# A change to a kernel

A Trainium2 kernel in raw Bass. Each change is traced through the code before it is run; then its result is given, and at the end why.

## The inputs

From the reference program:

~~~python
kernel_name = 'mk_adj_resnorm_d2_adj_r2_b9aadf'
_drawn_inputs = setup_inputs
def setup_inputs(seed: int=0):
    np.random.seed(seed)
    _w = jnp.asarray
    def _rec_inputs():
        import jax
        import jax.numpy as jnp
        _gk = jax.random.key(seed)
        x = 7.22e-05 + 1 * jax.random.normal(jax.random.fold_in(_gk, 1), (16, 512, 256), jnp.float32)
        _a = jax.random.bernoulli(jax.random.fold_in(_gk, 2), 0.00390625, (16, 512, 512))
        _a = jnp.logical_or(_a, jnp.swapaxes(_a, -1, -2))
        _a = jnp.logical_or(_a, jnp.eye(512, dtype=bool))
        _af = _a.astype(jnp.float32)
        _af = _af * jax.random.uniform(jax.random.fold_in(_gk, 3), (16, 512, 512), jnp.float32, 0.05, 1)
        adj = _af
        return (x, adj)
    x, adj = _rec_inputs()
    def _L0_gnn_setup():
        import jax, jax.numpy as jnp
        import numpy as np
        key = jax.random.key(seed)
        k1, k2, k3 = jax.random.split(key, 3)
        B, N, F, D = (8, 1024, 256, 256)
        x = jax.random.normal(k1, (B, N, F), dtype=jnp.float32)
        a = jax.random.uniform(k2, (B, N, N), dtype=jnp.float32)
        kernel = jax.random.normal(k3, (F, D), dtype=jnp.float32) * (1.0 / np.sqrt(F))
        return {'x': x, 'a': a, 'kernel': kernel}
    _L0_gnn_all = _L0_gnn_setup()
    _L0_gnn_in = {k: v for k, v in _L0_gnn_all.items() if k in ('kernel',)}
    del _L0_gnn_all
    def _L1_gnn_setup():
        import jax, jax.numpy as jnp
        import numpy as np
        B, N, D = (8, 1024, 256)
        key = jax.random.key(seed)
        ks = jax.random.split(key, 8)
        scale = 0.5 / np.sqrt(D)
        x = jax.random.normal(ks[0], (B, N, D), dtype=jnp.float32)
        adj = jax.random.uniform(ks[1], (B, N, N), dtype=jnp.float32)
        Wq_w = jax.random.normal(ks[2], (D, D), dtype=jnp.float32) * scale
        Wk_w = jax.random.normal(ks[3], (D, D), dtype=jnp.float32) * scale
        Wv_w = jax.random.normal(ks[4], (D, D), dtype=jnp.float32) * scale
        Wq_b = jnp.zeros((D,), dtype=jnp.float32)
        Wk_b = jnp.zeros((D,), dtype=jnp.float32)
        Wv_b = jnp.zeros((D,), dtype=jnp.float32)
        return {'x': x, 'adj': adj, 'Wq_w': Wq_w, 'Wq_b': Wq_b, 'Wk_w': Wk_w, 'Wk_b': Wk_b, 'Wv_w': Wv_w, 'Wv_b': Wv_b}
    _L1_gnn_all = _L1_gnn_setup()
    _L1_gnn_in = {k: v for k, v in _L1_gnn_all.items() if k in ('Wq_w', 'Wq_b', 'Wk_w', 'Wk_b', 'Wv_w', 'Wv_b')}
    del _L1_gnn_all
    return {'x': x, 'adj': adj, 'L0_gnn_kernel': _L0_gnn_in['kernel'], 'L1_gnn_Wq_w': _L1_gnn_in['Wq_w'], 'L1_gnn_Wq_b': _L1_gnn_in['Wq_b'], 'L1_gnn_Wk_w': _L1_gnn_in['Wk_w'], 'L1_gnn_Wk_b': _L1_gnn_in['Wk_b'], 'L1_gnn_Wv_w': _L1_gnn_in['Wv_w'], 'L1_gnn_Wv_b': _L1_gnn_in['Wv_b']}
def setup_inputs(seed=0):
    import zlib
    import numpy as np
    out = dict(_drawn_inputs(seed))
    spreads = {'L1_gnn_Wq_b': (0.0, 0.1), 'L1_gnn_Wk_b': (0.0, 0.1), 'L1_gnn_Wv_b': (0.0, 0.1)}
    factors = {}
    for name, (base, spread) in spreads.items():
        noise = np.random.default_rng([zlib.crc32(name.encode()), seed]).standard_normal(out[name].shape)
        drawn = base * np.exp(spread * noise) if base else spread * noise
        out[name] = jnp.asarray(drawn.astype(out[name].dtype))
    for name, factor in factors.items():
        out[name] = (out[name] * factor).astype(out[name].dtype)
    return out
~~~

## The kernel

This version passes the check below. Parts that the changes do not touch are left out, as marked.

~~~python
import concourse.bass as bass
from concourse import mybir
from contextlib import ExitStack
P = 128
GRAPHS = 16
NODES = 512
FEATURES = 256
BLOCKS = NODES // P
CHUNKS = FEATURES // P
HALF = NODES // 2
VCOLS = FEATURES + 2
BANK = 512
EPS = 1e-5
COPIES = 64
def build(nc, x, adj_t, w0, wq_bq, wk, wv_t, bq_rep, bk_rep, bv_rep, identity, out):
    f32, f32r = mybir.dt.float32, mybir.dt.float32r
    ALU, ACT, AX = mybir.AluOpType, mybir.ActivationFunctionType, mybir.AxisListType
    with ExitStack() as ctx:
        def sbuf(name, shape, dtype=f32):
            return ctx.enter_context(nc.sbuf_tensor(name, shape, dtype))
        def sem(name):
            return ctx.enter_context(nc.semaphore(name))
        adj = sbuf("adj", [P, 2, BLOCKS, NODES])
        xin = sbuf("xin", [P, 2, BLOCKS, FEATURES])
        adj_h = sbuf("adj_h", [P, BLOCKS, NODES], f32r)
        adj_l = sbuf("adj_l", [P, BLOCKS, NODES], f32r)
        x_h = sbuf("x_h", [P, BLOCKS, FEATURES], f32r)
        x_l = sbuf("x_l", [P, BLOCKS, FEATURES], f32r)
        warm = sbuf("warm", [P, HALF], f32r)
        t_h = sbuf("t_h", [P, CHUNKS, NODES], f32r)
        t_l = sbuf("t_l", [P, CHUNKS, NODES], f32r)
        r = sbuf("r", [P, BLOCKS, FEATURES])
        x1 = sbuf("x1", [P, BLOCKS, FEATURES])
        x1b = sbuf("x1b", [P, BLOCKS, FEATURES])
        x1t_h = sbuf("x1t_h", [P, CHUNKS, NODES], f32r)
        x1t_l = sbuf("x1t_l", [P, CHUNKS, NODES], f32r)
        y_h = sbuf("y_h", [P, CHUNKS, NODES], f32r)
        y_l = sbuf("y_l", [P, CHUNKS, NODES], f32r)
        v_h = sbuf("v_h", [P, BLOCKS, VCOLS], f32r)
        v_l = sbuf("v_l", [P, BLOCKS, VCOLS], f32r)
        c_key = sbuf("c_key", [P, BLOCKS])
        expo = sbuf("expo", [P, BLOCKS, NODES])
        wgt = sbuf("wgt", [P, BLOCKS, NODES])
        wgt_h = sbuf("wgt_h", [P, BLOCKS, NODES], f32r)
        wgt_l = sbuf("wgt_l", [P, BLOCKS, NODES], f32r)
        u = sbuf("u", [P, BLOCKS, FEATURES])
        yout = sbuf("yout", [P, 2, BLOCKS, FEATURES])
        x_abs = sbuf("x_abs", [P, BLOCKS, FEATURES])
        x_sum = sbuf("x_sum", [P, BLOCKS])
        neg_half = sbuf("neg_half", [P, BLOCKS])
        stats1 = sbuf("stats1", [P, BLOCKS, 6])
# ... lines 52 to 78 left out
        psum = ctx.enter_context(nc.psum_tensor("psum", [P, 8, BANK], f32))
        Y_BANK = [4, 5]
        V_BANK = [6, 7, 2, 3]
        S_BANK = [4, 5, 0, 1]
        O_BANK = [2, 3]
        Q_BANK = [4, 5, 6, 7]
        X1T_BANK = [2, 3]
        T_BANK = [0, 1]
        FOLD_BANK = [4, 5]
        BIAS_BANK = 6
        WARM_BANK = 7
        x_in = [sem("x_in0"), sem("x_in1")]
        x0_in = [sem(f"x0_in{k}") for k in range(BLOCKS)]
        adj_in = [[sem(f"adj_in{k}_{p}") for p in range(2)] for k in range(BLOCKS)]
        stored = [sem("stored0"), sem("stored1")]
        last_stored = [sem(f"last_stored{n}") for n in range(3)]
        w0_in, wk_in, wq_in, wv_in, bv_in, id_in = (
            sem(n) for n in ("w0_in", "wk_in", "wq_in", "wv_in", "bv_in", "id_in"))
        bk_in, bqr_in = sem("bk_in"), sem("bqr_in")
        warm_set, const_set, w0h_out, w0l_out = sem("warm_set"), sem("const_set"), sem("w0h_out"), sem("w0l_out")
        fold_mm, bias_mm, bias_out = sem("fold_mm"), sem("bias_mm"), sem("bias_out")
        wqkh_out, wqkl_out = sem("wqkh_out"), sem("wqkl_out")
        wvc_out, wvh_out, wvl_out = sem("wvc_out"), sem("wvh_out"), sem("wvl_out")
        x0h_out, x0l_out = sem("x0h_out"), sem("x0l_out")
        xh_out, xl_out = sem("xh_out"), sem("xl_out")
        adjh_out, adjl_out = sem("adjh_out"), sem("adjl_out")
        t_mm, th_out, tl_out = sem("t_mm"), sem("th_out"), sem("tl_out")
        o_mm, r_out = sem("o_mm"), sem("r_out")
        xsum_out = sem("xsum_out")
        mv1_out, var1_out = sem("mv1_out"), sem("var1_out")
# ... lines 109 to 114 left out
        c_out = sem("c_out")
        s_mm, exp_out = sem("s_mm"), sem("exp_out")
        wgt_out, wgth_out, wgtl_out = sem("wgt_out"), sem("wgth_out"), sem("wgtl_out")
        q_mm, rsum_out, u_out = sem("q_mm"), sem("rsum_out"), sem("u_out")
        mv2_out, var2_out, rstd2_out, shift2_out = sem("mv2_out"), sem("var2_out"), sem("rstd2_out"), sem("shift2_out")
        norm_out, norm_out_dve = sem("norm_out"), sem("norm_out_dve")
        def reach(engine, semaphore, i, m, each, nth):
            value = m * each + nth
            if isinstance(i, int):
                if i * each + value > 0:
                    engine.wait_ge(semaphore, i * each + value)
            else:
                engine.wait_ge(semaphore, i * each + value)
        def reach_dma(engine, by_parity, i, m, earlier=0):
            value = 16 * (m // 2 + 1 - earlier)
            if isinstance(i, int):
                if 8 * i + value > 0:
                    engine.wait_ge(by_parity[m % 2], 8 * i + value)
            else:
                engine.wait_ge(by_parity[m % 2], i * 8 + value)
        def exists(i, m):
            return not isinstance(i, int) or 0 <= i + m < GRAPHS
        def is_first(i, m):
            return isinstance(i, int) and i + m == 0
        def is_last(i, m):
            return isinstance(i, int) and i + m == GRAPHS - 1
        def each_turn(engine, turn):
            for b in range(-2, 2):
                turn(0, b)
            with engine.Fori(1, GRAPHS // 2 - 2) as pair:
                for m in range(2):
                    turn(pair * 2, m)
            for b in range(GRAPHS - 4, GRAPHS + 1):
                turn(0, b)
        def graph(dram, i, m):
            return dram[bass.ds(i + m, 1), :, :].rearrange("g p n -> (g p) n")
        def passes(high, low, moving_high, moving_low):
            return ((high, moving_high), (high, moving_low), (low, moving_high))
        def low_last(high, low, moving_high, moving_low):
            return ([(high, mv, c) for c in range(CHUNKS) for mv in (moving_high, moving_low)]
                    + [(low, moving_high, c) for c in range(CHUNKS)])
        block = ctx.enter_context(nc.Block())
        @block.sync
        def _(sp):
            def load_x(i, m):
                sp.dma_start(xin[:, m % 2].rearrange("p k f -> p (k f)"), graph(x, i, m)).then_inc(x_in[m % 2], 16)
            def store_last(part, blocks):
                cols = slice(blocks[0] * FEATURES, (blocks[-1] + 1) * FEATURES)
                sp.dma_start(out[GRAPHS - 1, :, cols],
                             yout[:, (GRAPHS - 1) % 2, blocks[0]:blocks[-1] + 1, :].rearrange("p k f -> p (k f)")
                             ).then_inc(last_stored[part], 16)
            def load_adj(i, m, k):
                sp.dma_start(adj[:, m % 2, k, :], graph(adj_t, i, m)[:, k * NODES:(k + 1) * NODES]
                             ).then_inc(adj_in[k][m % 2], 16)
            for k in range(BLOCKS):
                sp.dma_start(xin[:, 0, k, :], x[0, :, k * FEATURES:(k + 1) * FEATURES]).then_inc(x0_in[k], 16)
                load_adj(0, 0, k)
            for tile, dram, loaded in ((w0_f, w0, w0_in), (wk_f, wk, wk_in), (wq_f, wq_bq, wq_in)):
                sp.dma_start(tile[:, :, :].rearrange("p k f -> p (k f)"), dram).then_inc(loaded, 16)
            load_x(0, 1)
            sp.dma_start(bkr[:, :, :].rearrange("p k f -> p (k f)"), bk_rep).then_inc(bk_in, 16)
            sp.dma_start(bqr[:, :, :].rearrange("p k f -> p (k f)"), bq_rep).then_inc(bqr_in, 16)
            for k in range(BLOCKS):
                load_adj(0, 1, k)
            sp.dma_start(ident[:, :], identity).then_inc(id_in, 16)
            sp.dma_start(wv_f[:, :, :].rearrange("p k f -> p (k f)"), wv_t).then_inc(wv_in, 16)
            sp.dma_start(bv[:, :], bv_rep).then_inc(bv_in, 16)
            def turn(i, m):
                if exists(i, m) and exists(i, m + 2):
                    for k in range(BLOCKS):
                        reach(sp, wgt_out, i, m, 4, k + 1)
                        load_adj(i, m + 2, k)
                if exists(i, m - 1):
                    if is_last(i, m - 1):
                        for k in (2, 3):
                            sp.wait_ge(norm_out_dve, k - 1)
                            store_last(k - 1, (k,))
                    else:
                        reach(sp, norm_out, i, m - 1, 2, 2)
                        sp.dma_start(graph(out, i, m - 1), yout[:, (m - 1) % 2].rearrange("p k f -> p (k f)")
                                     ).then_inc(stored[(m - 1) % 2], 16)
                if exists(i, m + 1) and exists(i, m + 3):
                    reach(sp, r_out, i, m + 1, 2, 2)
                    load_x(i, m + 3)
                if is_last(i, m):
                    sp.wait_ge(norm_out, 2 * GRAPHS - 1)
                    store_last(0, (0, 1))
            each_turn(sp, turn)
            sp.wait_ge(stored[0], 16 * GRAPHS // 2)
            sp.wait_ge(stored[1], 16 * (GRAPHS // 2 - 1))
            for part in range(3):
                sp.wait_ge(last_stored[part], 16)
        @block.tensor
        def _(pe):
            def fold_weights():
                pe.wait_ge(wk_in, 16)
                pe.wait_ge(wq_in, 16)
                for c in range(CHUNKS):
                    for o in range(CHUNKS):
                        last = nc.tensor.matmul(psum[:, FOLD_BANK[c], 0:VCOLS], wk_f[:, o, c * P:(c + 1) * P],
                                                wq_f[:, o, :], start=(o == 0), stop=(o == CHUNKS - 1))
                last.then_inc(fold_mm, 1)
            def fold_biases():
                pe.wait_ge(bk_in, 16)
                pe.wait_ge(bqr_in, 16)
                for c in range(CHUNKS):
                    for o in range(CHUNKS):
                        nc.tensor.matmul(psum[:, BIAS_BANK, c * COPIES:(c + 1) * COPIES], wq_f[:, o, c * P:(c + 1) * P],
                                         bkr[:, o, :], start=(o == 0), stop=(o == CHUNKS - 1))
                for o in range(CHUNKS):
                    last = nc.tensor.matmul(psum[:, BIAS_BANK, CHUNKS * COPIES:(CHUNKS + 1) * COPIES], bqr[:, o, :],
                                            bkr[:, o, :], start=(o == 0), stop=(o == CHUNKS - 1))
                last.then_inc(bias_mm, 1)
            def make_y(i, m):
                def add_high(fo, c):
                    for w in (wqk_h, wqk_l):
                        nc.tensor.matmul(psum[:, Y_BANK[fo], :], w[:, c, fo * P:(fo + 1) * P], x1t_h[:, c, :],
                                         start=(c == 0 and w is wqk_h), stop=False)
                def add_low(fo, c):
                    return nc.tensor.matmul(psum[:, Y_BANK[fo], :], wqk_h[:, c, fo * P:(fo + 1) * P], x1t_l[:, c, :],
                                            start=False, stop=(c == CHUNKS - 1))
                reach(pe, u_out, i, m - 1, 4, 2)
# ... lines 237 to 248 left out
            def make_v(i, m):
                reach(pe, u_out, i, m - 1, 4, 4)
                for k in range(BLOCKS):
                    rows = slice(k * P, (k + 1) * P)
                    for n, (st, mv, c) in enumerate(low_last(x1t_h, x1t_l, wv_h, wv_l)):
                        last = nc.tensor.matmul(psum[:, V_BANK[k], 0:VCOLS], st[:, c, rows], mv[:, c, :],
                                                start=(n == 0), stop=(n == 3 * CHUNKS - 1))
                    if k % 2:
                        last.then_inc(v_mm, 1)
            def make_scores(i, m):
                reach(pe, yh_out, i, m, 2, 2)
                reach(pe, yl_out, i, m, 2, 2)
                for k in range(BLOCKS):
                    if k == 2 and exists(i, m + 1):
                        reach(pe, tl_out, i, m + 1, 2, 2)
                    rows = slice(k * P, (k + 1) * P)
                    for n, (st, mv, c) in enumerate(low_last(y_h, y_l, x1t_h, x1t_l)):
                        last = nc.tensor.matmul(psum[:, S_BANK[k], :], st[:, c, rows], mv[:, c, :],
                                                start=(n == 0), stop=(n == 3 * CHUNKS - 1))
                    last.then_inc(s_mm, 1)
            def add_to_t(f, k):
                cols = slice(f * P, (f + 1) * P)
                for n, (st, mv) in enumerate(passes(x_h, x_l, adj_h, adj_l)):
                    last = nc.tensor.matmul(psum[:, T_BANK[f], :], st[:, k, cols], mv[:, k, :],
                                            start=(k == 0 and n == 0), stop=(k == BLOCKS - 1 and n == 2))
                return last
            def make_first_t():
                for k in range(BLOCKS):
                    pe.wait_ge(x0h_out, k + 1)
                    pe.wait_ge(x0l_out, k + 1)
                    pe.wait_ge(adjh_out, k + 1)
                    pe.wait_ge(adjl_out, k + 1)
                    for f in range(CHUNKS):
                        last = add_to_t(f, k)
                        if k == BLOCKS - 1:
                            last.then_inc(t_mm, 1)
            def make_t(i, m, f):
                if f == 0:
                    reach(pe, xh_out, i, m, 1, 0)
                    reach(pe, xl_out, i, m, 1, 0)
                    reach(pe, exp_out, i, m - 2, 4, 4)
                for k in range(BLOCKS):
                    if f == 0:
                        reach(pe, adjh_out, i, m, 4, k + 1)
                        reach(pe, adjl_out, i, m, 4, k + 1)
                    last = add_to_t(f, k)
                last.then_inc(t_mm, 1)
# ... lines 296 to 323 left out
            def make_x1t(i, m, half):
                reach(pe, x1_out, i, m, 2, half + 1)
                for c in range(CHUNKS):
                    for k in (2 * half, 2 * half + 1):
                        if c == 0 and k % 2:
                            reach(pe, x1_out_act, i, m, 2, half + 1)
                        last = nc.tensor.transpose(psum[:, X1T_BANK[c], k * P:(k + 1) * P],
                                                   x1[:, k, c * P:(c + 1) * P], ident[:, :])
                    if half == 1:
                        last.then_inc(x1t_mm, 1)
            def keep_warm(products):
                for _ in range(products):
                    nc.tensor.matmul(psum[:, WARM_BANK, 0:HALF], warm[:, 0:P], warm[:, :], start=True, stop=True)
            pe.wait_ge(warm_set, 1)
            keep_warm(19)
            def turn(i, m):
                if exists(i, m):
                    if is_first(i, m):
                        pe.wait_ge(wqkh_out, 1)
                        pe.wait_ge(wqkl_out, 1)
                        pe.wait_ge(wvc_out, 1)
                        pe.wait_ge(bias_out, 1)
                    make_y(i, m)
                    if is_first(i, m):
                        pe.wait_ge(wvh_out, 1)
                        pe.wait_ge(wvl_out, 1)
                    make_v(i, m)
                    make_scores(i, m)
                if exists(i, m + 1):
                    if is_first(i, m + 1):
                        pe.wait_ge(w0h_out, 1)
                        pe.wait_ge(w0l_out, 1)
                    make_o(i, m + 1)
                    if is_first(i, m + 1):
                        fold_weights()
                        fold_biases()
                if is_last(i, m):
                    make_attention(i, m, range(BLOCKS), (0, 1))
                    make_attention(i, m, (0, 1), (2, 3))
                    make_attention(i, m, (2,), (2, 3))
                    make_attention(i, m, (3,), (2, 3))
                elif exists(i, m):
                    for q in range(3):
                        make_attention(i, m, (q,))
                    if exists(i, m + 2):
                        make_attention(i, m, (3,))
                if is_first(i, m + 2):
                    make_first_t()
                elif exists(i, m + 2):
                    make_t(i, m + 2, 0)
                if exists(i, m + 1):
                    if is_first(i, m + 1):
                        pe.wait_ge(id_in, 16)
                    make_x1t(i, m + 1, 0)
                    if exists(i, m) and not exists(i, m + 2):
                        make_attention(i, m, (3,), (0,))
                    make_x1t(i, m + 1, 1)
                    if exists(i, m) and not exists(i, m + 2):
                        make_attention(i, m, (3,), range(1, BLOCKS))
                if exists(i, m + 2) and not is_first(i, m + 2):
                    make_t(i, m + 2, 1)
            each_turn(pe, turn)
        @block.scalar
        def _(act):
            flat = lambda t: t[:, :, :].rearrange("p a b -> p (a b)")
            nc.scalar.preload_act_table(ACT.Exp)
            def split_x(i, m):
                reach_dma(act, x_in, i, m, earlier=(m + 1) % 2)
                nc.scalar.activation(x_h[:, :, :], xin[:, m % 2], ACT.Copy).then_inc(xh_out, 1)
            def split_adj(i, m, k):
                reach_dma(act, adj_in[k], i, m)
                nc.scalar.activation(adj_h[:, k, :], adj[:, m % 2, k, :], ACT.Copy).then_inc(adjh_out, 1)
            def split_t(i, m, f):
                reach(act, t_mm, i, m, 2, f + 1)
                nc.scalar.activation(t_h[:, f, :], psum[:, T_BANK[f], :], ACT.Copy).then_inc(th_out, 1)
            def sum_x(i, m):
                for k in range(BLOCKS):
                    last = nc.scalar.activation(x_abs[:, k, :], xin[:, m % 2, k, :], ACT.Abs,
                                                accum_out=x_sum[:, k:k + 1])
                last.then_inc(xsum_out, 1)
            for k in range(BLOCKS):
                act.wait_ge(x0_in[k], 16)
                nc.scalar.activation(x_h[:, k], xin[:, 0, k], ACT.Copy).then_inc(x0h_out, 1)
                split_adj(0, 0, k)
            def normalise(i, m, pair):
                reach(act, shift2_out, i, m, 2, pair + 1)
                if pair == 0:
                    reach_dma(act, stored, i, m - 2)
                for k in (2 * pair, 2 * pair + 1):
                    last = nc.scalar.activation(yout[:, m % 2, k, :], u[:, k, :], ACT.Identity,
                                                bias=shift2[:, k:k + 1], scale=rstd2[:, k:k + 1])
                last.then_inc(norm_out, 1)
            def scale_x1(i, m, half):
                k = 2 * half + 1
                reach(act, shift1_out, i, m, 2, half + 1)
                nc.scalar.activation(x1[:, k, :], r[:, k, :], ACT.Identity, bias=shift1[:, k:k + 1],
                                     scale=mrstd1[:, k:k + 1]).then_inc(x1_out_act, 1)
            def turn(i, m):
                now, after, later = exists(i, m), exists(i, m + 1), exists(i, m + 2)
                if after:
                    split_t(i, m + 1, 1)
                if now:
                    for fo in range(CHUNKS):
                        if is_first(i, m) and fo == 0:
                            act.wait_ge(bias_out, 1)
                        reach(act, y_mm, i, m, 2, fo + 1)
                        nc.scalar.activation(y_h[:, fo, :], psum[:, Y_BANK[fo], :], ACT.Identity,
                                             bias=y_bias[:, fo:fo + 1]).then_inc(yh_out, 1)
                if later and not is_first(i, m + 2):
                    split_x(i, m + 2)
                if is_first(i, m + 2):
                    act.wait_ge(w0_in, 16)
                    nc.scalar.activation(flat(w0_h), flat(w0_f), ACT.Copy).then_inc(w0h_out, 1)
                if now:
                    for pair in range(2):
                        reach(act, v_mm, i, m, 2, pair + 1)
                        b = V_BANK[2 * pair]
                        nc.scalar.activation(v_h[:, 2 * pair:2 * pair + 2, 0:FEATURES], psum[:, b:b + 2, 0:FEATURES],
                                             ACT.Copy).then_inc(vh_out, 1)
                def split_weights(k):
                    reach(act, wgt_out, i, m, 4, k + 1)
                    nc.scalar.activation(wgt_h[:, k, :], wgt[:, k, :], ACT.Copy).then_inc(wgth_out, 1)
                if now:
                    reach(act, c_out, i, m, 1, 1)
                    for k in range(BLOCKS):
                        reach(act, s_mm, i, m, 4, k + 1)
                        nc.scalar.activation(expo[:, k, :], psum[:, S_BANK[k], :], ACT.Exp,
                                             bias=c_key[:, k:k + 1]).then_inc(exp_out, 1)
                        if k:
                            split_weights(k - 1)
                    split_weights(BLOCKS - 1)
                if is_first(i, m + 1):
                    act.wait_ge(fold_mm, 1)
                    nc.scalar.activation(wqk_h[:, :, :], psum[:, FOLD_BANK[0]:FOLD_BANK[0] + 2, 0:FEATURES],
                                         ACT.Copy).then_inc(wqkh_out, 1)
                if later and not is_first(i, m + 2):
                    split_adj(i, m + 2, 0)
                    split_adj(i, m + 2, 1)
                if exists(i, m - 1) and not is_last(i, m - 1):
                    normalise(i, m - 1, 0)
                    normalise(i, m - 1, 1)
                if later and not is_first(i, m + 2):
                    split_adj(i, m + 2, 2)
                if after:
                    scale_x1(i, m + 1, 0)
                if later and not is_first(i, m + 2):
                    split_adj(i, m + 2, 3)
                if after:
                    scale_x1(i, m + 1, 1)
                if later:
                    split_t(i, m + 2, 0)
                if after:
                    for c in range(CHUNKS):
                        reach(act, x1t_mm, i, m + 1, 2, c + 1)
                        nc.scalar.activation(x1t_h[:, c, :], psum[:, X1T_BANK[c], :], ACT.Copy).then_inc(x1th_out, 1)
                if later:
                    sum_x(i, m + 2)
                if is_first(i, m + 1):
                    act.wait_ge(wvc_out, 1)
                    nc.scalar.activation(flat(wv_h), flat(wv_f), ACT.Copy).then_inc(wvh_out, 1)
                if is_last(i, m):
                    normalise(i, m, 0)
            each_turn(act, turn)
        @block.vector
        def _(dve):
            as32 = lambda ap: ap.bitcast(f32)
            nc.vector.memset(as32(warm[:, :]), 0.0).then_inc(warm_set, 1)
            nc.vector.memset(neg_half[:, :], -0.5).then_inc(const_set, 1)
            nc.vector.memset(as32(v_h[:, :, FEATURES:FEATURES + 1]), 1.0)
            nc.vector.memset(as32(v_h[:, :, FEATURES + 1:VCOLS]), 0.0)
            nc.vector.memset(as32(v_l[:, :, FEATURES:VCOLS]), 0.0)
            def split_t(i, m, f):
                reach(dve, th_out, i, m, 2, f + 1)
                nc.vector.tensor_tensor(t_l[:, f, :], psum[:, T_BANK[f], :], as32(t_h[:, f, :]),
                                        ALU.subtract).then_inc(tl_out, 1)
            def invert_sums(i, m, queries):
                for q in queries:
                    reach(dve, q_mm, i, m, 4, q + 1)
                    nc.vector.reciprocal(rsum[:, q:q + 1], psum[:, Q_BANK[q], FEATURES:FEATURES + 1]).then_inc(rsum_out, 1)
            def add_attention(i, m, queries):
                if queries[0] == 0:
                    reach(dve, x1b_out, i, m, 1, 1)
                for q in queries:
                    reach(dve, rsum_out, i, m, 4, q + 1)
                    nc.vector.scalar_tensor_tensor(u[:, q, :], psum[:, Q_BANK[q], 0:FEATURES], rsum[:, q:q + 1],
                                                   x1b[:, q, :], ALU.mult, ALU.add).then_inc(u_out, 1)
            def sum_statistics(i, m, queries):
                for q in queries:
                    reach(dve, u_out, i, m, 4, q + 1)
                    nc.vector.bn_stats(stats2[:, q, :], u[:, q, :])
            def find_variances(i, m, pairs):
                dve.drain()
                for pair in pairs:
                    for q in (2 * pair, 2 * pair + 1):
                        last = nc.vector.bn_aggr(mv2[:, q, :], stats2[:, q, :])
                    last.then_inc(mv2_out, 1)
                for pair in pairs:
                    blocks = slice(2 * pair, 2 * pair + 2)
                    reach(dve, mv2_out, i, m, 2, pair + 1)
                    nc.vector.tensor_scalar(var2[:, blocks], mv2[:, blocks, 1], EPS, None, ALU.add).then_inc(var2_out, 1)
            def find_shift(i, m, pair):
                blocks = slice(2 * pair, 2 * pair + 2)
                reach(dve, rstd2_out, i, m, 2, pair + 1)
                nc.vector.scalar_tensor_tensor(shift2[:, blocks], mv2[:, blocks, 0], -1.0, rstd2[:, blocks],
                                               ALU.mult, ALU.mult).then_inc(shift2_out, 1)
            def turn(i, m):
                now, after, later = exists(i, m), exists(i, m + 1), exists(i, m + 2)
                finish = exists(i, m - 1) and not is_last(i, m - 1)
                if exists(i, m - 1) and is_last(i, m - 1):
                    invert_sums(i, m - 1, (2, 3))
                    dve.wait_ge(norm_out, 2 * GRAPHS - 2)
                    add_attention(i, m - 1, (2, 3))
                    find_shift(i, m - 1, 0)
# ... lines 537 to 543 left out
                if is_first(i, m + 2):
                    for k in range(BLOCKS):
                        dve.wait_ge(adjh_out, k + 1)
                        nc.vector.tensor_tensor(adj_l[:, k, :], adj[:, 0, k, :], as32(adj_h[:, k, :]),
                                                ALU.subtract).then_inc(adjl_out, 1)
                if after:
                    split_t(i, m + 1, 1)
                for fo in range(CHUNKS):
                    if finish:
                        sum_statistics(i, m - 1, (2 * fo, 2 * fo + 1))
                    if now:
                        reach(dve, yh_out, i, m, 2, fo + 1)
                        nc.vector.scalar_tensor_tensor(y_l[:, fo, :], psum[:, Y_BANK[fo], :], y_bias[:, fo:fo + 1],
                                                       as32(y_h[:, fo, :]), ALU.add, ALU.subtract).then_inc(yl_out, 1)
                if finish:
                    find_variances(i, m - 1, (0, 1))
                if now:
                    for pair in range(2):
                        reach(dve, vh_out, i, m, 2, pair + 1)
                        b = V_BANK[2 * pair]
                        if pair == 1:
                            for p, col in ((0, V_BANK[0]), (1, V_BANK[2])):
                                last = nc.vector.tensor_scalar(c_key[:, 2 * p:2 * p + 2], psum[:, col:col + 2, FEATURES],
                                                               bqbk[:, 0:1], None, ALU.add)
                            last.then_inc(c_out, 1)
                        nc.vector.tensor_tensor(v_l[:, 2 * pair:2 * pair + 2, 0:FEATURES], psum[:, b:b + 2, 0:FEATURES],
                                                as32(v_h[:, 2 * pair:2 * pair + 2, 0:FEATURES]),
                                                ALU.subtract).then_inc(vl_out, 1)
                if finish:
                    find_shift(i, m - 1, 0)
                    find_shift(i, m - 1, 1)
                def split_weights(k):
                    reach(dve, wgth_out, i, m, 4, k + 1)
                    nc.vector.tensor_tensor(wgt_l[:, k, :], wgt[:, k, :], as32(wgt_h[:, k, :]),
                                            ALU.subtract).then_inc(wgtl_out, 1)
                if now:
                    for k in range(BLOCKS):
                        reach(dve, exp_out, i, m, 4, k + 1)
                        nc.vector.tensor_tensor(wgt[:, k, :], expo[:, k, :], adj[:, m % 2, k, :],
                                                ALU.mult).then_inc(wgt_out, 1)
                        if k:
                            split_weights(k - 1)
                    split_weights(BLOCKS - 1)
                if after:
                    for half in range(2):
                        blocks = slice(2 * half, 2 * half + 2)
                        reach(dve, o_mm, i, m + 1, 2, half + 1)
                        nc.vector.scalar_tensor_tensor(r[:, blocks, :].rearrange("p k f -> p (k f)"),
                                                       psum[:, O_BANK[half], :], 0.0,
                                                       xin[:, (m + 1) % 2, blocks, :].rearrange("p k f -> p (k f)"),
                                                       ALU.max, ALU.add).then_inc(r_out, 1)
                        reach(dve, r_out, i, m + 1, 2, half + 1)
                        for k in (2 * half, 2 * half + 1):
                            nc.vector.bn_stats(stats1[:, k, :], r[:, k, :])
# ... lines 598 to 616 left out
                if is_last(i, m):
                    dve.wait_ge(norm_out, 2 * GRAPHS - 3)
                    invert_sums(i, m, (0, 1))
                    add_attention(i, m, (0, 1))
                elif now:
                    reach(dve, norm_out, i, m - 1, 2, 2)
                    invert_sums(i, m, range(BLOCKS))
                    add_attention(i, m, range(BLOCKS))
                if later:
                    split_t(i, m + 2, 0)
                if is_first(i, m + 1):
                    dve.wait_ge(wqkh_out, 1)
                    nc.vector.tensor_tensor(wqk_l[:, :, :], psum[:, FOLD_BANK[0]:FOLD_BANK[0] + 2, 0:FEATURES],
                                            as32(wqk_h[:, :, :]), ALU.subtract).then_inc(wqkl_out, 1)
                    dve.wait_ge(bias_mm, 1)
                    nc.vector.tensor_copy(bqbk[:, :], psum[:, BIAS_BANK, CHUNKS * COPIES:CHUNKS * COPIES + 1])
                    nc.vector.tensor_copy(y_bias[:, :], psum[:, BIAS_BANK, 0:CHUNKS * COPIES:COPIES]).then_inc(bias_out, 1)
                if after:
                    for c in range(CHUNKS):
                        reach(dve, x1th_out, i, m + 1, 2, c + 1)
                        nc.vector.tensor_tensor(x1t_l[:, c, :], psum[:, X1T_BANK[c], :], as32(x1t_h[:, c, :]),
                                                ALU.subtract).then_inc(x1tl_out, 1)
                if is_first(i, m + 1):
                    dve.wait_ge(wv_in, 16)
                    nc.vector.tensor_copy(wv_f[:, :, FEATURES],
                                          psum[:, FOLD_BANK[0]:FOLD_BANK[0] + 2, FEATURES]).then_inc(wvc_out, 1)
                if is_last(i, m):
                    sum_statistics(i, m, (0, 1))
                    find_variances(i, m, (0,))
            each_turn(dve, turn)
        @block.gpsimd
        def _(pool):
            flat = lambda t: t[:, :, :].rearrange("p a b -> p (a b)")
            as32 = lambda ap: ap.bitcast(f32)
            def split_x(i, m):
                reach(pool, xh_out, i, m, 1, 0)
                nc.gpsimd.tensor_tensor(x_l[:, :, :], xin[:, m % 2], as32(x_h[:, :, :]),
                                        ALU.subtract).then_inc(xl_out, 1)
            def split_adj(i, m, blocks):
                for k in blocks:
                    reach(pool, adjh_out, i, m, 4, k + 1)
                    nc.gpsimd.tensor_tensor(adj_l[:, k, :], adj[:, m % 2, k, :], as32(adj_h[:, k, :]),
                                            ALU.subtract).then_inc(adjl_out, 1)
            def find_deviation(i, m, pair):
                blocks = slice(2 * pair, 2 * pair + 2)
                reach(pool, var2_out, i, m, 2, pair + 1)
                nc.gpsimd.tensor_tensor(rstd2[:, blocks], var2[:, blocks], neg_half[:, blocks],
                                        ALU.pow).then_inc(rstd2_out, 1)
            def find_first_deviation(i, m, half):
                blocks = slice(2 * half, 2 * half + 2)
                reach(pool, var1_out, i, m, 2, half + 1)
                nc.gpsimd.tensor_tensor(rstd1[:, blocks], var1[:, blocks], neg_half[:, blocks],
                                        ALU.pow).then_inc(rstd1_out, 1)
            for k in range(BLOCKS):
                pool.wait_ge(x0h_out, k + 1)
                nc.gpsimd.tensor_tensor(x_l[:, k], xin[:, 0, k], as32(x_h[:, k]), ALU.subtract).then_inc(x0l_out, 1)
            pool.wait_ge(w0h_out, 1)
            nc.gpsimd.tensor_tensor(flat(w0_l), flat(w0_f), as32(flat(w0_h)), ALU.subtract).then_inc(w0l_out, 1)
            pool.wait_ge(const_set, 1)
            def turn(i, m):
                loads = exists(i, m + 2) and not is_first(i, m + 2)
                if exists(i, m):
                    if is_first(i, m):
                        pool.wait_ge(bv_in, 16)
                    reach(pool, x1_out, i, m, 2, 2)
                    reach(pool, x1_out_act, i, m, 2, 2)
                    reach(pool, u_out, i, m - 1, 4, 4)
                    nc.gpsimd.tensor_tensor(x1b[:, :, :], x1[:, :, :],
                                            bv[:, :].unsqueeze(1).to_broadcast([P, BLOCKS, FEATURES]),
                                            ALU.add).then_inc(x1b_out, 1)
                if exists(i, m - 1):
                    if not is_last(i, m - 1):
                        find_deviation(i, m - 1, 0)
                    find_deviation(i, m - 1, 1)
                if loads:
                    split_x(i, m + 2)
                    split_adj(i, m + 2, (0, 1))
                if exists(i, m + 1):
                    find_first_deviation(i, m + 1, 0)
                if loads:
                    split_adj(i, m + 2, (2,))
                if exists(i, m + 1):
                    find_first_deviation(i, m + 1, 1)
                if loads:
                    split_adj(i, m + 2, (3,))
                if is_first(i, m + 1):
                    pool.wait_ge(wvh_out, 1)
                    nc.gpsimd.tensor_tensor(flat(wv_l), flat(wv_f), as32(flat(wv_h)), ALU.subtract).then_inc(wvl_out, 1)
                if is_last(i, m):
                    find_deviation(i, m, 0)
            each_turn(pool, turn)
def kernel(x, adj, L0_gnn_kernel, L1_gnn_Wq_w, L1_gnn_Wq_b, L1_gnn_Wk_w, L1_gnn_Wk_b, L1_gnn_Wv_w, L1_gnn_Wv_b):
    import numpy as np
    import concourse.bacc as bacc
    from concourse import mybir as mb
    from concourse.bass_utils import run_bass_kernel_spmd
    def by_partition(a):
        a = np.asarray(a)
        *lead, rows, n = a.shape
        a = a.reshape(*lead, rows // P, P, n)
        return np.ascontiguousarray(np.moveaxis(a, -3, -2).reshape(*lead, P, rows // P * n))
    wv_t = np.asarray(L1_gnn_Wv_w).T
    wv_t = np.concatenate([wv_t, np.zeros((FEATURES, VCOLS - FEATURES), wv_t.dtype)], axis=1)
    bq = np.asarray(L1_gnn_Wq_b)[:, None]
    wq_bq = np.concatenate([np.asarray(L1_gnn_Wq_w), bq, np.zeros_like(bq)], axis=1)
    ins = {
        "x": by_partition(x),
        "adj_t": by_partition(np.swapaxes(np.asarray(adj), 1, 2)),
        "w0": by_partition(L0_gnn_kernel),
        "wq_bq": by_partition(wq_bq),
# ... lines 727 to 734 left out
    args = [nc.dram_tensor(f"in_{n}", a.shape, mb.dt.from_np(a.dtype), kind="ExternalInput").ap() for n, a in ins.items()]
    out = nc.dram_tensor("out", (GRAPHS, P, BLOCKS * FEATURES), mb.dt.float32, kind="ExternalOutput").ap()
# ... lines 737 to 741 left out
~~~

## The check

Each version is built for the chip and then run in the instruction-level simulator with its race detector on. The run must end, and the outputs must be finite and agree with the reference within bounds. A version can fail by a data race, a semaphore race, a deadlock, NaN or inf, wrong values, a read of memory that it has not written, or a refusal by the build. The simulator fills memory that was never written with NaN and refuses most reads of bytes that still belong to an earlier tile. The race detector takes semaphore waits and drains, with what follows from them, as order. Queue order serves between TensorE's matmuls and transposes, except in the row-tile case below; on another engine it does not order a compute instruction's write after an earlier compute instruction's read, whatever the distance. It also counts as data races, when nothing orders them, two engines on one PSUM bank and 32-partition quadrant, reads included; two matmuls from different row tiles of one tiling mode into one bank and quadrant; and two Pool instructions in which different Q7 cores both read or both write the same 16 partitions, the cores being counted from each operand's start partition. A wait on an engine's compute instruction covers its earlier compute instructions. Most reads of SBUF or PSUM bytes last written under another tensor's name are refused, padding included.

## Change 1, to the kernel above

~~~diff
--- before.py
+++ after.py
@@ -12,6 +12,8 @@
 BANK = 512
 EPS = 1e-5
 COPIES = 64
+RING = 3
+SIX = 6
 def build(nc, x, adj_t, w0, wq_bq, wk, wv_t, bq_rep, bk_rep, bv_rep, identity, out):
     f32, f32r = mybir.dt.float32, mybir.dt.float32r
     ALU, ACT, AX = mybir.AluOpType, mybir.ActivationFunctionType, mybir.AxisListType
@@ -20,7 +22,7 @@
             return ctx.enter_context(nc.sbuf_tensor(name, shape, dtype))
         def sem(name):
             return ctx.enter_context(nc.semaphore(name))
-        adj = sbuf("adj", [P, 2, BLOCKS, NODES])
+        adj = sbuf("adj", [P, RING, BLOCKS, NODES])
         xin = sbuf("xin", [P, 2, BLOCKS, FEATURES])
         adj_h = sbuf("adj_h", [P, BLOCKS, NODES], f32r)
         adj_l = sbuf("adj_l", [P, BLOCKS, NODES], f32r)
@@ -39,7 +41,6 @@
         v_h = sbuf("v_h", [P, BLOCKS, VCOLS], f32r)
         v_l = sbuf("v_l", [P, BLOCKS, VCOLS], f32r)
         c_key = sbuf("c_key", [P, BLOCKS])
-        expo = sbuf("expo", [P, BLOCKS, NODES])
         wgt = sbuf("wgt", [P, BLOCKS, NODES])
         wgt_h = sbuf("wgt_h", [P, BLOCKS, NODES], f32r)
         wgt_l = sbuf("wgt_l", [P, BLOCKS, NODES], f32r)
@@ -89,7 +90,7 @@
         WARM_BANK = 7
         x_in = [sem("x_in0"), sem("x_in1")]
         x0_in = [sem(f"x0_in{k}") for k in range(BLOCKS)]
-        adj_in = [[sem(f"adj_in{k}_{p}") for p in range(2)] for k in range(BLOCKS)]
+        adj_in = [[sem(f"adj_in{k}_{p}") for p in range(RING)] for k in range(BLOCKS)]
         stored = [sem("stored0"), sem("stored1")]
         last_stored = [sem(f"last_stored{n}") for n in range(3)]
         w0_in, wk_in, wq_in, wv_in, bv_in, id_in = (
@@ -121,17 +122,18 @@
         def reach(engine, semaphore, i, m, each, nth):
             value = m * each + nth
             if isinstance(i, int):
-                if i * each + value > 0:
-                    engine.wait_ge(semaphore, i * each + value)
+                if value > 0:
+                    engine.wait_ge(semaphore, value)
             else:
-                engine.wait_ge(semaphore, i * each + value)
-        def reach_dma(engine, by_parity, i, m, earlier=0):
-            value = 16 * (m // 2 + 1 - earlier)
+                engine.wait_ge(semaphore, i * (SIX * each) + value)
+        def reach_dma(engine, by_turn, i, m, earlier=0):
+            depth = len(by_turn)
+            value = 16 * (m // depth + 1 - earlier)
             if isinstance(i, int):
-                if 8 * i + value > 0:
-                    engine.wait_ge(by_parity[m % 2], 8 * i + value)
+                if value > 0:
+                    engine.wait_ge(by_turn[m % depth], value)
             else:
-                engine.wait_ge(by_parity[m % 2], i * 8 + value)
+                engine.wait_ge(by_turn[m % depth], i * (16 * SIX // depth) + value)
         def exists(i, m):
             return not isinstance(i, int) or 0 <= i + m < GRAPHS
         def is_first(i, m):
@@ -141,13 +143,13 @@
         def each_turn(engine, turn):
             for b in range(-2, 2):
                 turn(0, b)
-            with engine.Fori(1, GRAPHS // 2 - 2) as pair:
-                for m in range(2):
-                    turn(pair * 2, m)
-            for b in range(GRAPHS - 4, GRAPHS + 1):
+            with engine.Fori(0, 2) as i:
+                for m in range(2, 2 + SIX):
+                    turn(i, m)
+            for b in range(GRAPHS - 2, GRAPHS + 1):
                 turn(0, b)
         def graph(dram, i, m):
-            return dram[bass.ds(i + m, 1), :, :].rearrange("g p n -> (g p) n")
+            return dram[bass.ds(i * SIX + m, 1), :, :].rearrange("g p n -> (g p) n")
         def passes(high, low, moving_high, moving_low):
             return ((high, moving_high), (high, moving_low), (low, moving_high))
         def low_last(high, low, moving_high, moving_low):
@@ -164,7 +166,7 @@
                              yout[:, (GRAPHS - 1) % 2, blocks[0]:blocks[-1] + 1, :].rearrange("p k f -> p (k f)")
                              ).then_inc(last_stored[part], 16)
             def load_adj(i, m, k):
-                sp.dma_start(adj[:, m % 2, k, :], graph(adj_t, i, m)[:, k * NODES:(k + 1) * NODES]
+                sp.dma_start(adj[:, m % RING, k, :], graph(adj_t, i, m)[:, k * NODES:(k + 1) * NODES]
                              ).then_inc(adj_in[k][m % 2], 16)
             for k in range(BLOCKS):
                 sp.dma_start(xin[:, 0, k, :], x[0, :, k * FEATURES:(k + 1) * FEATURES]).then_inc(x0_in[k], 16)
@@ -182,8 +184,10 @@
             def turn(i, m):
                 if exists(i, m) and exists(i, m + 2):
                     for k in range(BLOCKS):
-                        reach(sp, wgt_out, i, m, 4, k + 1)
+                        reach(sp, wgt_out, i, m - 1, 4, k + 1)
                         load_adj(i, m + 2, k)
+                    reach(sp, r_out, i, m, 2, 2)
+                    load_x(i, m + 2)
                 if exists(i, m - 1):
                     if is_last(i, m - 1):
                         for k in (2, 3):
@@ -193,9 +197,6 @@
                         reach(sp, norm_out, i, m - 1, 2, 2)
                         sp.dma_start(graph(out, i, m - 1), yout[:, (m - 1) % 2].rearrange("p k f -> p (k f)")
                                      ).then_inc(stored[(m - 1) % 2], 16)
-                if exists(i, m + 1) and exists(i, m + 3):
-                    reach(sp, r_out, i, m + 1, 2, 2)
-                    load_x(i, m + 3)
                 if is_last(i, m):
                     sp.wait_ge(norm_out, 2 * GRAPHS - 1)
                     store_last(0, (0, 1))
@@ -392,7 +393,7 @@
                 nc.scalar.activation(x_h[:, :, :], xin[:, m % 2], ACT.Copy).then_inc(xh_out, 1)
             def split_adj(i, m, k):
                 reach_dma(act, adj_in[k], i, m)
-                nc.scalar.activation(adj_h[:, k, :], adj[:, m % 2, k, :], ACT.Copy).then_inc(adjh_out, 1)
+                nc.scalar.activation(adj_h[:, k, :], adj[:, m % RING, k, :], ACT.Copy).then_inc(adjh_out, 1)
             def split_t(i, m, f):
                 reach(act, t_mm, i, m, 2, f + 1)
                 nc.scalar.activation(t_h[:, f, :], psum[:, T_BANK[f], :], ACT.Copy).then_inc(th_out, 1)
@@ -420,8 +421,12 @@
                                      scale=mrstd1[:, k:k + 1]).then_inc(x1_out_act, 1)
             def turn(i, m):
                 now, after, later = exists(i, m), exists(i, m + 1), exists(i, m + 2)
+                loads = later and not is_first(i, m + 2)
                 if after:
                     split_t(i, m + 1, 1)
+                if loads:
+                    split_adj(i, m + 2, 0)
+                    split_adj(i, m + 2, 1)
                 if now:
                     for fo in range(CHUNKS):
                         if is_first(i, m) and fo == 0:
@@ -429,7 +434,8 @@
                         reach(act, y_mm, i, m, 2, fo + 1)
                         nc.scalar.activation(y_h[:, fo, :], psum[:, Y_BANK[fo], :], ACT.Identity,
                                              bias=y_bias[:, fo:fo + 1]).then_inc(yh_out, 1)
-                if later and not is_first(i, m + 2):
+                if loads:
+                    split_adj(i, m + 2, 2)
                     split_x(i, m + 2)
                 if is_first(i, m + 2):
                     act.wait_ge(w0_in, 16)
@@ -447,7 +453,7 @@
                     reach(act, c_out, i, m, 1, 1)
                     for k in range(BLOCKS):
                         reach(act, s_mm, i, m, 4, k + 1)
-                        nc.scalar.activation(expo[:, k, :], psum[:, S_BANK[k], :], ACT.Exp,
+                        nc.scalar.activation(wgt[:, k, :], psum[:, S_BANK[k], :], ACT.Exp,
                                              bias=c_key[:, k:k + 1]).then_inc(exp_out, 1)
                         if k:
                             split_weights(k - 1)
@@ -456,19 +462,13 @@
                     act.wait_ge(fold_mm, 1)
                     nc.scalar.activation(wqk_h[:, :, :], psum[:, FOLD_BANK[0]:FOLD_BANK[0] + 2, 0:FEATURES],
                                          ACT.Copy).then_inc(wqkh_out, 1)
-                if later and not is_first(i, m + 2):
-                    split_adj(i, m + 2, 0)
-                    split_adj(i, m + 2, 1)
+                if loads:
+                    split_adj(i, m + 2, 3)
                 if exists(i, m - 1) and not is_last(i, m - 1):
                     normalise(i, m - 1, 0)
                     normalise(i, m - 1, 1)
-                if later and not is_first(i, m + 2):
-                    split_adj(i, m + 2, 2)
                 if after:
                     scale_x1(i, m + 1, 0)
-                if later and not is_first(i, m + 2):
-                    split_adj(i, m + 2, 3)
-                if after:
                     scale_x1(i, m + 1, 1)
                 if later:
                     split_t(i, m + 2, 0)
@@ -579,7 +579,7 @@
                 if now:
                     for k in range(BLOCKS):
                         reach(dve, exp_out, i, m, 4, k + 1)
-                        nc.vector.tensor_tensor(wgt[:, k, :], expo[:, k, :], adj[:, m % 2, k, :],
+                        nc.vector.tensor_tensor(wgt[:, k, :], wgt[:, k, :], adj[:, m % RING, k, :],
                                                 ALU.mult).then_inc(wgt_out, 1)
                         if k:
                             split_weights(k - 1)
@@ -655,7 +655,7 @@
             def split_adj(i, m, blocks):
                 for k in blocks:
                     reach(pool, adjh_out, i, m, 4, k + 1)
-                    nc.gpsimd.tensor_tensor(adj_l[:, k, :], adj[:, m % 2, k, :], as32(adj_h[:, k, :]),
+                    nc.gpsimd.tensor_tensor(adj_l[:, k, :], adj[:, m % RING, k, :], as32(adj_h[:, k, :]),
                                             ALU.subtract).then_inc(adjl_out, 1)
             def find_deviation(i, m, pair):
                 blocks = slice(2 * pair, 2 * pair + 2)
@@ -684,21 +684,18 @@
                     nc.gpsimd.tensor_tensor(x1b[:, :, :], x1[:, :, :],
                                             bv[:, :].unsqueeze(1).to_broadcast([P, BLOCKS, FEATURES]),
                                             ALU.add).then_inc(x1b_out, 1)
+                if loads:
+                    split_adj(i, m + 2, (0, 1, 2))
                 if exists(i, m - 1):
                     if not is_last(i, m - 1):
                         find_deviation(i, m - 1, 0)
                     find_deviation(i, m - 1, 1)
                 if loads:
                     split_x(i, m + 2)
-                    split_adj(i, m + 2, (0, 1))
+                    split_adj(i, m + 2, (3,))
                 if exists(i, m + 1):
                     find_first_deviation(i, m + 1, 0)
-                if loads:
-                    split_adj(i, m + 2, (2,))
-                if exists(i, m + 1):
                     find_first_deviation(i, m + 1, 1)
-                if loads:
-                    split_adj(i, m + 2, (3,))
                 if is_first(i, m + 1):
                     pool.wait_ge(wvh_out, 1)
                     nc.gpsimd.tensor_tensor(flat(wv_l), flat(wv_f), as32(flat(wv_h)), ALU.subtract).then_inc(wvl_out, 1)
~~~

### Trace

1. The diff, hunk by hunk.
- Constants `RING = 3` and `SIX = 6` appear.
- `adj` grows from 2 to 3 slots and `expo` goes away.
- `adj_in` becomes `BLOCKS` lists of 3 semaphores.
- `reach` and `reach_dma` count in trips of six graphs, and `reach_dma` takes its depth from the list length.
- `each_turn` runs turns -2..1, then `Fori(0, 2)` over m = 2..7, then 14..16. `graph` indexes `i * SIX + m`.
- `load_adj` writes slot `m % RING`; its `then_inc` line is a context line.
- SP's turn waits for `wgt_out` of m - 1 and loads x for m + 2 in the same turn.
- ACT's `split_adj` reads slot `m % RING` and moves earlier; the Exp writes `wgt`.
- DVE multiplies `wgt` in place by `adj[:, m % RING]`.
- Pool's `split_adj` uses the ring slot and is reordered.

2. Space. One `adj` slot is 4 * 512 * 4 = 8192 bytes per partition, and `expo` was also 8192. The total is unchanged.

3. Trip arithmetic. Turns -2..1 use i = 0; the loop covers 2..7 and 8..13; the tail covers 14, 15, 16. Every turn runs once. For `reach` with each = 4 and trip 1, m = 2, the value is 24 + 8 + nth, which is graph 8's count. For `x_in`, depth 2 gives 48 per trip, three loads per parity. For `adj_in`, depth 3 gives 32 per trip, two loads per slot. For `split_x` at m = 2, `earlier` is 1 and the value is 16, which allows for graph 0 having come through `x0_in`. At m = 3 it is 32, graphs 1 and 3. The counts agree with themselves.

4. Slot reuse in `adj`. Does the load of m + 2 overwrite a live slot? Slot (m + 2) % 3 equals (m - 1) % 3. SP waits for `reach(sp, wgt_out, i, m - 1, 4, k + 1)`, and the multiply that increments it is the last reader of block k of graph m - 1; the ACT and Pool splits of that graph feed the T matmuls that lead to it. The slot is free by then. At m = 0 the value is -4 + k + 1 <= 0, so no wait is emitted; slot 2 is empty and needs none.

5. Which semaphore does each load raise, and which does its reader await? The load ends `.then_inc(adj_in[k][m % 2], 16)`. The reader uses `engine.wait_ge(by_turn[m % depth], value)` with depth 3.
- Graph 0: raises index 0; reader awaits index 0 >= 16.
- Graph 1: raises 1; reader awaits 1 >= 16.
- Graph 2: raises 0; reader awaits index 2 >= 16.
- Graph 3: raises 1; reader awaits index 0 >= 32.
The two indices part at graph 2.

6. Index 2 of each `adj_in[k]`. Does any printed line raise it? Every `load_adj` uses `m % 2`, so only indices 0 and 1 rise. ACT's turn 0 has `loads` true, and `split_adj(0, 2, 0)` awaits `adj_in[0][2] >= 16`. Nothing meets it. ACT stops there, and with it the Y activations and everything behind them. That is a certain hang if the run gets so far.

7. What happens on index 0 before that? ACT's prologue runs `split_adj(0, 0, k)`, awaiting `adj_in[k][0] >= 16` for graph 0. SP's turns -2 and -1 issue nothing: `exists(i, m)` is false, and so is the store branch. In turn 0 SP issues `load_adj(0, 2, k)` with no wait in front (step 4), since the prologue of SP holds no wait either. So graph 0's and graph 2's loads of block k are both in flight, each adding 16 to `adj_in[k][0]`, with nothing between them and no order against ACT's wait.

8. Does the shared queue order them? Both are issued by SP. The Trainium skill's DMA page says completion is not FIFO per issuing engine, and that two DMAs in flight on one semaphore can let a wait pass before the earlier one has fully landed, their engines' increments mixing. ACT's wait for 16 can thus be met by graph 2's increments together with or instead of graph 0's. That is the form of a semaphore race. Before the change the second load on the parity semaphore stood behind `wgt_out` of graph 0, hence behind ACT's wait; the removed delay was that order.

9. Which comes first? Graph 2's loads stand on the queue after about twenty others and need no engine to progress. ACT reaches turn 0's wait only after the first T, the O product and the x1 chain. The doubled use of index 0 is therefore exposed before the hang.

10. The in-place `wgt`. The Exp of graph m writes block k after `s_mm`; the scores wait for `yl_out` of m, which DVE raises after all its `split_weights` of m - 1, and those follow ACT's `wgt_h` copies through `wgth_out`. DVE multiplies after `exp_out`, and `split_weights` follows `wgt_out`. Ordered.

11. The earlier `adj_h` writes. ACT first runs `split_t(i, m + 1, 1)`, which awaits the last T matmul of m + 1, the reader of the former `adj_h` and `adj_l`. Pool's writes of `adj_l` wait for `adjh_out`. PSUM is untouched.

12. SP's x load: `reach(sp, r_out, i, m, 2, 2)` covers DVE's last read of `xin` for graph m, and slot (m + 2) % 2 is the same slot. The rows of DVE that consume `x_sum` are left out, so `sum_x` is not traced further.

13. Weighing. Two faults come from the one unaltered `m % 2`: unordered increments from loads 0 and 2 on `adj_in[k][0]` while ACT awaits 16, and a wait on `adj_in[0][2]` that nothing raises. Both hold on every schedule. The forecast is that the race detector reports the semaphore race first; if it tolerates two loads from one queue on one semaphore, the run hangs at ACT's turn 0.

Verdict before the run: it fails with a semaphore race (chance of passing: 2 in 100).

### Result

The version failed with a semaphore race.

~~~text
SemaphoreRace: SP (I-73) increments semaphore 106:adj_in0_0 from 16 to 32 and is not ordered after Activation (I-2618)'s wait for it >= 16, which can be met by SP (I-53) (incremented it to 16) and also by this update: on hardware the wait may pass after either.
~~~

## Trying a fix

Steps 5, 7 and 8 found it: I-53 is graph 0's block-0 load, I-73 graph 2's, both raising `adj_in0_0` against Activation's I-2618 wait. The load needs index `m % RING`, matching slot and waiter. The other printed `m % 2` uses belong to two-deep buffers.

~~~diff
--- before.py
+++ after.py
@@ -168,5 +168,5 @@
             def load_adj(i, m, k):
                 sp.dma_start(adj[:, m % RING, k, :], graph(adj_t, i, m)[:, k * NODES:(k + 1) * NODES]
-                             ).then_inc(adj_in[k][m % 2], 16)
+                             ).then_inc(adj_in[k][m % RING], 16)
             for k in range(BLOCKS):
                 sp.dma_start(xin[:, 0, k, :], x[0, :, k * FEATURES:(k + 1) * FEATURES]).then_inc(x0_in[k], 16)
~~~

Graph 2 now raises index 2, which ACT awaits, so the hang of step 6 goes too. The next load on index 0 is graph 3's, behind `wgt_out` of graph 0 and so behind ACT's wait. Counts come to two loads per slot and trip, matching 32. Space and semaphore number stay. The remaining risk is a race or wrong order in the moved splits, the later x load or left-out lines, which the first fault could have hidden; none is visible in the printed order. Chance of passing: 88 in 100.

The patched version passed the check.

The pass confirms that index `m % RING` cures the fault: each load now raises the semaphore that its reader awaits, so the hang foreseen in step 6 is gone too. It adds no wait and gives up no part of the change. The moved splits, the later x load and the in-place `wgt` passed only together, so none is proven alone, and the patched version was not run on a chip. No other printed place needs mending.

## Why change 1 failed

The rule behind the message is that an increment which a wait does not count must be ordered after that wait, or after the increments that the wait counts; graph 2's load was ordered after neither. The Trainium skill's DMA page gives the danger: with two DMAs in flight on one semaphore, a wait can pass before the first has fully landed. Before the change, `wgt_out` of the earlier graph gave that order.

On a chip ACT could copy a partly landed block, and its later wait on `adj_in[0][2]`, which nothing raised, would hang; neither was run there.

The trace in hindsight. Steps 5, 7 and 8 decided it and hold: mismatched indices, no wait before graph 2's load, and a DMA page by which completion is not FIFO per issuing engine.

Step 12 left `sum_x` untraced because of left-out lines. The pass bears out the in-place `wgt`, the slot reuse and the trip counts in the simulator. Step 6's hang was not reached in the failing run, and the patched version, in which index 2 is raised, ran to its end.

To carry over. When a DMA ring is deepened, check that the index of the semaphore raised by each load matches the index its reader awaits, and that a second load on one semaphore is ordered after the wait for the first, or after the first's full increment.
